# A change to a kernel

A Trainium2 kernel in raw Bass. Each change is traced through the code before it is run; then its result is given, and at the end why.

## The inputs

The reference program's inputs, by name, type and shape:

~~~text
x: float32 [2, 512, 1024]
ctx_4096: float32 [2, 1024, 1024]
L0_attn_Wq: float32 [1024, 1024]
L0_attn_Wk: float32 [1024, 256]
L0_attn_Wv: float32 [1024, 256]
L0_attn_Wo: float32 [1024, 1024]
L0_xattn_x1_scale: float32 [1]
L0_xattn_x1_zp: float32 [1]
L0_xattn_x2_scale: float32 [1]
L0_xattn_x2_zp: float32 [1]
L0_ffn_weight: float32 [1024, 1024]
L0_ffn_bias: float32 [1024]
~~~

## The kernel

This version passes the check below. Parts that the changes do not touch are left out, as marked.

~~~python
from contextlib import ExitStack
import numpy as np
import concourse.bass as bass
import concourse.mybir as mybir
F32 = mybir.dt.float32
F16 = mybir.dt.float16
I16 = mybir.dt.int16
U8 = mybir.dt.uint8
ALU = mybir.AluOpType
ACT = mybir.ActivationFunctionType
AX = mybir.AxisListType
P = 128
B, T, D = 2, 512, 1024
S2 = 1024
HEADS, KV, DH = 32, 8, 32
HG = HEADS // KV
HALF = DH // 2
KT = D // P
TT = T // P
NT = B * TT
NG = B * KV
VW = 2 * DH
SLOTS = 7
UNITS = 11
EPS = 1e-5
X_SCALE = 2.0 ** 6
W_SCALE = 2.0 ** 8
QK_SCALE = 2.0 ** 2
V_SCALE = 2.0 ** 4
P_LOG_SCALE = 12 * float(np.log(2.0))
M_UNIT = 2.0 ** 7
MASKED = -60000.0
EXP_SCALE = 1.0 / (QK_SCALE ** 2 * float(np.sqrt(DH)))
MAGIC = 1.5 * 2.0 ** 23
QMAX = 255.0
Q16MIN, Q16MAX, FRAC = -32768.0, 32767.0, 256.0
SEG = [0, 512, 1024, 896]
SCORES = 1280
QK_ROWS = 3 * DH
ST_ROWS = QK_ROWS + 2
def build(nc, x, ctx_in, s1, z1, s2, z2, ffn_wt, ffn_b, weights, rope_t, ident_t, half_t, out):
# ... lines 42 to 45 left out
    NCH = 10
    with ExitStack() as es:
        def sb(name, shape, dt):
            return es.enter_context(nc.sbuf_tensor(name, shape, dt))
        def sem(name):
            return es.enter_context(nc.semaphore(name))
        xT = sb("xT", [P, 2, B * KT, T], F16)
# ... lines 53 to 63 left out
        rope = sb("rope", [P, 2, T], F32)
# ... lines 65 to 75 left out
        dsum = sb("dsum", [P, T // DH, DH], F32)
        dcol = sb("dcol", [P, T // DH], F32)
# ... lines 78 to 90 left out
        osum = dsum[:, :, :].rearrange("p c r -> p (c r)")
# ... lines 92 to 96 left out
        def ph(head):
            return p_high_slots[head % SLOTS]
        def pl(head):
            return p_low_slots[head % SLOTS]
# ... lines 101 to 118 left out
        ps = es.enter_context(nc.psum_tensor("ps", [P, 8, 512], F32))
        st_ps = ps[:, 0:3, :].rearrange("p a n -> p (a n)")
        NUM, DEN, FILL, FLAG = 5, 6, 7, 0
        def mt_ps():
            return ps[0:HG * TT, NUM, 0:P]
        scr = nc.dram_tensor("rope_scratch", (NG + 4, DH, 2, HG, T), F16, kind="Internal").ap()
# ... lines 125 to 136 left out
        proj_done, rope_mul = sem("proj_done"), sem("rope_mul")
# ... lines 138 to 146 left out
        den_rows, den_inv, den_cols = sem("den_rows"), sem("den_inv"), sem("den_cols")
        o_norm = sem("o_norm")
        ot_hi, ot_lo = sem("ot_hi"), sem("ot_lo")
        xres_in = [sem(f"xres_in{i}") for i in range(2)]
        wo_done, wo_added = sem("wo_done"), sem("wo_added")
# ... lines 152 to 169 left out
        FILLED = 5
        def unit(n):
            G, u = divmod(n, UNITS)
            if u < 4:
                return G, 3, (u,)
            if u < 8:
                return G, 2, (u - 4,)
            if u < 10:
                return G, 1, (2 * (u - 8), 2 * (u - 8) + 1)
            return G, 0, tuple(range(HG))
        def ahead(G, i):
            n = UNITS * (G + 1) + FILLED + i
            return (n,) if n < UNITS * NG else ()
        def one(i):
            return bass.ds(i, 1)
        def load_weight(eng, c):
            eng.dma_start(wst[:, c % 2, :, :, :], weights[c]).then_inc(w_in[c % 2], 16)
        def weight_part(c, hl):
            reg, tile = (wkv, 2 * c) if c < 2 else (wq_sb, 2 * (c - 2)) if c < 6 else (wo_sb, 2 * (c - 6))
            return reg[:, hl, tile:tile + 2, :, :].rearrange("p n k c -> p (n k c)")
        def weight_raw(c):
            return wst[:, c % 2, :, :, :].rearrange("p n k c -> p (n k c)")
        def ln_cols(i):
            return slice(*LN_STEPS[i])
        FIRST_SCORES = {(8, 0): (0,), (8, 1): (1,), (9, 0): (2, 3), (9, 1): (4, 5), (10, 0): (6, 7), (10, 1): (8, 9, 10),
                        (11, 1): (11, 12, 13, 14, 15)}
        LN_STEPS = [(0, 2), (2, 4), (4, 6), (6, 8), (0, 4), (4, 6), (6, 7), (7, 8), (0, 4), (4, 6), (6, 8)]
        LN2, LN3 = 4, 8
        def q1_step(t):
            return LN2 + max(0, t - 4 if t > 5 else t // 4)
        def xq_step(t):
            return LN3 + max(0, t // 2 - 1)
        def p_free(eng, head):
            if head >= SLOTS:
                eng.wait_ge(pv_done, (head - SLOTS) // HG + 1)
        def two_banks(at):
            return ps[:, at:at + 2, :]
        def ctx_acc(t):
            return two_banks(4 if t < TT or t % 2 else 6)
        def ffn_acc(t):
            return two_banks(4 if t % 2 else 6)
        def fw_slot(i):
            return stage[:, i, :] if i < 4 else fw_tiles[:, i - 4, :] if i < 6 else extra if i == 6 else tmp[:, 0, :]
        def fw_bits(k):
            return vbits[:, k, :] if k < 4 else fbits[:, k - 4, :]
        def ft_bank(t):
            return 1 + t % 3
        def ft_dst(t, hl):
            b = t // TT
            return xT[:, hl, KT * b:KT * b + KT, P * (t % TT):P * (t % TT) + P]
        def ft_bits(t):
            return ps[:, ft_bank(t), :].bitcast(I16).rearrange("p (k n) -> p k n", k=KT)
        def half(h):
            return slice(512 * h, 512 * h + 512)
        def flat(ap):
            return ap.rearrange("p a n -> p (a n)")
        @block.sync
        def _(sp):
            for t in range(TT):
                sp.dma_start(xin[:, t, :], x_tiles[:, t, :]).then_inc(xin_in[t], 16)
            for c in range(2):
                load_weight(sp, c)
            sp.dma_start(rope[:, :, :], rope_t.rearrange("s p t -> p s t")).then_inc(const_in, 16)
            sp.dma_start(halves[:, :, :], half_t.rearrange("s p t -> p s t")).then_inc(const_in, 16)
            for i, v in enumerate((s1, s2, z1, z2)):
                sp.dma_start(qs[:, i:i + 1], v.rearrange("(a n) -> a n", a=1).broadcast_to([P, 1])).then_inc(par_in, 16)
            for t in range(TT):
                sp.wait_ge(xt_done, 2 * t + 2)
                sp.dma_start(xin[:, t, :], x_tiles[:, TT + t, :]).then_inc(xin_in[t], 16)
            def to_scratch(n):
                for hl, made in enumerate((rope_hi, rope_lo)):
                    sp.wait_ge(made, n + 1)
                    sp.dma_start(scr[n, :, hl, :, :], xhl[n % 2][:, hl, :]).then_inc(scr_written[n % 2], 16)
            def from_scratch(n, to, slot, parts):
                sp.wait_ge(scr_written[n % 2], 32 * (n // 2 + 1))
                if n >= 2:
                    sp.wait_ge(stack_ready[n % 2], 48 * (n // 2))
                for part, hl in enumerate(parts):
                    sp.dma_start(to[DH * part:DH * part + DH, slot:slot + HG, :], scr[n, :, hl, :, :]).then_inc(stack_ready[n % 2], 16)
            def k_stack(n):
                from_scratch(n, kstack, HG * n, (0, 0, 1))
            def q_stack(n):
                from_scratch(n, qstack, (n - 4) % KV * HG, (0, 1, 0))
# ... lines 253 to 258 left out
            def maxima(G):
                sp.wait_ge(mrow_ready, G + 1)
                for hl in range(2):
                    row = QK_ROWS + hl
                    sp.dma_start(qstack[row:row + 1, bass.ds(G % KV * HG, HG), :], mrow[:, hl, :]).then_inc(mrow_in, 16)
            def residual_b0(c):
                sp.dma_start(xres[:, c % 2, :], x_tiles[:, c // 2, 512 * (c % 2):512 * (c % 2) + 512]).then_inc(xres_in[c % 2], 16)
# ... lines 266 to 292 left out
            def ffn_tile(i):
                sp.dma_start(fw_slot(i), ffn_tiles[:, i, :]).then_inc(stage_in[i], 16)
            def residual(c):
                sp.wait_ge(wo_added, c - 1)
                sp.dma_start(xres[:, c % 2, :], x_tiles[:, c // 2, 512 * (c % 2):512 * (c % 2) + 512]).then_inc(xres_in[c % 2], 16)
            def output_tile(t):
                sp.wait_ge(out_dve, t + 1)
                sp.dma_start(out_tiles[:, t, :], ffn_out[t % 4]).then_inc(out_written[t % 4], 16)
# ... lines 301 to 320 left out
        def _(act):
            act.dma_start(ident[:, :], ident_t).then_inc(ident_in, 16)
            def rstd(i):
                act.wait_ge(var_ready, i + 1)
                cols = ln_cols(i)
                nc.scalar.activation(rt[:, 1, cols], rt[:, 0, cols], ACT.Sqrt).then_inc(std_ready, 1)
            def xt_high(t):
                for h in range(2):
                    act.wait_ge(xt_done, 2 * t + h + 1)
                    dst = xT[:, 0, KT * (t // TT) + 4 * h:KT * (t // TT) + 4 * h + 4, P * (t % TT):P * (t % TT) + P]
                    nc.scalar.activation(dst, ps[:, 2 * (t % 2) + h, :].rearrange("p (k n) -> p k n", k=4),
                                         ACT.Copy).then_inc(xt_hi, 1)
            def weight_high(c):
                act.wait_ge(w_in[c % 2], 16 * (c // 2 + 1))
                nc.scalar.activation(weight_part(c, 0), weight_raw(c), ACT.Copy, scale=W_SCALE).then_inc(w_hi, 1)
            def next_weight(c):
                if c + 2 < NCH:
                    act.wait_ge(w_lo, c + 1)
                    load_weight(act, c + 2)
            def v_high(t):
                act.wait_ge(v_done, t + 1)
                nc.scalar.activation(vext[:, t % TT, KV * (t // TT):KV * (t // TT) + KV, 0:DH],
                                     ps[:, 4 + t % 2, 0:256].rearrange("p (k d) -> p k d", k=KV), ACT.Copy,
                                     scale=V_SCALE / (X_SCALE * W_SCALE)).then_inc(v_hi, 1)
            def normalise(t):
                act.wait_ge(norm_ready, t // 2 + 1)
                nc.scalar.activation(xin[:, t % TT, :], xin[:, t % TT, :], ACT.Identity, scale=rt[:, 4, t:t + 1],
                                     bias=rt[:, 5, t:t + 1]).then_inc(xn_ready, 1)
            def rope_high(n):
                act.wait_ge(rope_x, n + 1)
                if n >= 2:
                    act.wait_ge(scr_written[n % 2], 32 * (n // 2))
                nc.scalar.activation(xhl[n % 2][:, 0, :], rx, ACT.Copy).then_inc(rope_hi, 1)
            rstd(0)
            normalise(0)
# ... lines 356 to 394 left out
            def exp(G, j):
                act.wait_ge(st_done, G * 4 + (j + 1))
                if G or j >= 2:
                    act.wait_ge(pl_done[(j + 2) % HG], G + (j >= 2))
                nc.scalar.activation(ebuf[:, j % 2, :], st_ps[:, 0:SCORES], ACT.Exp, scale=EXP_SCALE,
                                     bias=P_LOG_SCALE).then_inc(e_done, 1)
            def p_high(G, j):
                act.wait_ge(e_done, G * 4 + (j + 1))
                p_free(act, HG * G + j)
                nc.scalar.activation(ph(HG * G + j), ebuf[:, j % 2, :], ACT.Copy).then_inc(ph_done, 1)
            def ot_high(G):
                act.wait_ge(o_norm, G + 1)
                nc.scalar.activation(xT[:, 0, G, :], osum, ACT.Copy).then_inc(ot_hi, 1)
            rope_high(10)
            rope_high(11)
            act.wait_ge(w_lo, NCH)
            def ctx(i, e, visit):
                act.wait_ge(ctx_in[e], visit)
                if not (isinstance(visit, int) and visit == 16):
                    act.wait_ge(ctx_done, i - 1)
                nc.scalar.activation(bytes8[:, e, :], ctx_st[:, e, :], ACT.Identity, scale=qs[:, 5:6],
                                     bias=qs[:, 3:4]).then_inc(ctx_byte, 1)
            for G in range(NG):
                g = G - KV
                if g == 0:
                    act.wait_ge(par_ready, 1)
                exp(G, 0)
                p_high(G, 0)
                exp(G, 1)
                p_high(G, 1)
                if g >= 1:
                    ctx(g * 2 - 2, 0, g * 16)
                if 1 <= G <= KV:
                    rope_high(G + 11)
                exp(G, 2)
                p_high(G, 2)
                if G:
                    ot_high(G - 1)
                exp(G, 3)
                p_high(G, 3)
                if g >= 1:
                    ctx(g * 2 - 1, 1, g * 16)
            ot_high(NG - 1)
            def ln_q1(t):
                act.wait_ge(norm_ready, q1_step(t) + 1)
                if t < 2:
                    act.wait_ge(ctx_done, 15 + t)
                else:
                    act.wait_ge(q1_done, t - 1)
                nc.scalar.activation(bytes8[:, t % 2, :], x1[:, t, :], ACT.Identity, scale=rt[:, 4, t:t + 1],
                                     bias=rt[:, 5, t:t + 1]).then_inc(ln_affine, 1)
            def ln_xq(t):
                act.wait_ge(norm_ready, xq_step(t) + 1)
                if t == 0:
                    act.wait_ge(fw_int, 5)
                elif t >= 2:
                    act.wait_ge(ft_done, t - 1)
                nc.scalar.activation(xq16[:, t % 2, :], x1[:, t, :], ACT.Identity, scale=rt[:, 4, t:t + 1],
                                     bias=rt[:, 5, t:t + 1]).then_inc(xq_ready, 1)
            def q1_total(t):
                act.wait_ge(q1_done, t + 1)
                if t:
                    act.wait_ge(q1_sum, t)
                nc.scalar.activation(junk, q1[:, t % 2, :], ACT.Copy, accum_out=ra[:, 0, t:t + 1]).then_inc(q1_sum, 1)
            def q1t_copy(t):
                act.wait_ge(q1t_done, t + 1)
                b, tt = t // TT, t % TT
                nc.scalar.activation(xT[:, 0, KT * b:KT * b + KT, P * tt:P * tt + P],
                                     ps[:, 0, :].bitcast(F16).rearrange("p (k n) -> p k n", k=KT),
                                     ACT.Copy).then_inc(q1t_out, 1)
            def weight_int_high(k):
                if k == 0:
                    act.wait_ge(wo_done, 2 * NT)
                act.wait_ge(fw_int, k + 1)
                nc.scalar.activation(ffT[:, 0, k, :], fw_bits(k), ACT.Copy).then_inc(fw_hi, 1)
            def ft_high(t):
                act.wait_ge(ft_done, t + 1)
                nc.scalar.activation(ft_dst(t, 0), ft_bits(t), ACT.Copy).then_inc(ft_hi, 1)
            def acc_shift(t):
                act.wait_ge(acc_done, t + 1)
                if t == 0:
                    act.wait_ge(fw_lo, KT)
                if t >= 2:
                    act.wait_ge(out_biased, t - 1)
                nc.scalar.activation(acc16[:, t % 2, :], flat(ffn_acc(t)), ACT.Identity, scale=1.0 / FRAC,
                                     bias=qs[:, 13:14]).then_inc(acc_floor, 1)
            def acc_shift_half(h):
                t = NT - 1
                act.wait_ge(acc_done, t + 1 + h)
                if h == 0:
                    act.wait_ge(out_biased, t - 1)
                nc.scalar.activation(acc16[:, t % 2, half(h)], ffn_acc(t)[:, h, :], ACT.Identity, scale=1.0 / FRAC,
                                     bias=qs[:, 13:14]).then_inc(acc_floor, 1)
# ... lines 488 to 554 left out
        def _(dve):
            steps = [0]
            def link(ins):
                steps[0] += 1
                ins.then_inc(dve_step, 1)
                dve.wait_ge(dve_step, steps[0])
            def scalars():
                dve.wait_ge(par_in, 64)
                link(nc.vector.reciprocal(qs[:, 4:6], qs[:, 0:2]))
                link(nc.vector.tensor_scalar(qs[:, 6:8], qs[:, 2:4], MAGIC, MAGIC, ALU.add, ALU.subtract))
                link(nc.vector.tensor_scalar(qs[:, 6:8], qs[:, 6:8], 0.0, QMAX, ALU.max, ALU.min))
                link(nc.vector.tensor_tensor(qs[:, 8:10], qs[:, 2:4], qs[:, 6:8], ALU.subtract))
                link(nc.vector.memset(qs[:, 13:14], -(FRAC - 1) / (2 * FRAC)))
                link(nc.vector.tensor_tensor(qs[:, 14:15], qs[:, 0:1], qs[:, 1:2], ALU.mult))
                link(nc.vector.tensor_scalar(qs[:, 15:16], qs[:, 9:10], float(S2), None, ALU.mult))
                link(nc.vector.tensor_tensor(qs[:, 16:17], qs[:, 9:10], qs[:, 14:15], ALU.mult))
                link(nc.vector.tensor_scalar(qs[:, 18:19], qs[:, 16:17], -1.0, None, ALU.mult))
                nc.vector.tensor_tensor(qs[:, 17:18], qs[:, 8:9], qs[:, 14:15], ALU.mult).then_inc(par_ready, 1)
            def stats(t, src):
                for h in range(2):
                    link(nc.vector.bn_stats(stat[:, t, h, :], src[:, 512 * h:512 * h + 512]))
                link(nc.vector.bn_aggr(mv[:, t, :], stat[:, t, :, :]))
            def variance(i):
                c = ln_cols(i)
                nc.vector.tensor_scalar(rt[:, 0, c], mv[:, c, 1], EPS, None, ALU.add).then_inc(var_ready, 1)
# ... lines 580 to 593 left out
            def rstd(i, scale):
                variance(i)
                inverse(i, scale)
            def xt_low(t):
                for h in range(2):
                    dve.wait_ge(xt_hi, 2 * t + h + 1)
                    at = (slice(KT * (t // TT) + 4 * h, KT * (t // TT) + 4 * h + 4), slice(P * (t % TT), P * (t % TT) + P))
                    nc.vector.tensor_tensor(xT[:, 1, at[0], at[1]],
                                            ps[:, 2 * (t % 2) + h, :].rearrange("p (k n) -> p k n", k=4),
                                            xT[:, 0, at[0], at[1]], ALU.subtract).then_inc(xt_lo, 1)
            def weight_low(c):
                dve.wait_ge(w_hi, c + 1)
                nc.vector.scalar_tensor_tensor(weight_part(c, 1), weight_raw(c), W_SCALE, weight_part(c, 0), ALU.mult,
                                               ALU.subtract).then_inc(w_lo, 1)
            def v_low(t):
                dve.wait_ge(v_hi, t + 1)
                nc.vector.scalar_tensor_tensor(vext[:, t % TT, KV * (t // TT):KV * (t // TT) + KV, DH:2 * DH],
                                               ps[:, 4 + t % 2, 0:256].rearrange("p (k d) -> p k d", k=KV),
                                               V_SCALE / (X_SCALE * W_SCALE), vext[:, t % TT, KV * (t // TT):KV * (t // TT) + KV, 0:DH],
                                               ALU.mult, ALU.subtract).then_inc(v_lo, 1)
            def rotate(n, tile, ready=None):
                dve.wait_ge(*(ready or (proj_done, n + 1)))
                if not (isinstance(n, int) and n == 0):
                    dve.wait_ge(rope_x, n)
                nc.vector.tensor_tensor(rt1, tile, rope[:, 0, :], ALU.mult)
                nc.vector.tensor_tensor(rt2[0:64, :], tile[64:128, :], rope[64:128, 1, :], ALU.mult)
                nc.vector.tensor_tensor(rt2[64:128, :], tile[0:64, :], rope[0:64, 1, :], ALU.mult).then_inc(rope_mul, 1)
            def scores_max(n):
                G, qt, heads = unit(n)
                if n % UNITS == 0 and G >= 2:
                    dve.wait_ge(mt_done, G - 1)
                dve.wait_ge(s_done, n + 1)
                w = P * (qt + 1)
                nc.vector.reduce_max(mt[:, G % 2, heads[0]:heads[-1] + 1, qt:qt + 1],
                                     ps[:, 3 + n % 2, 0:w * len(heads)].rearrange("p (h n) -> p h n", n=w), AX.X).then_inc(s_max, 1)
            def split_max(G):
                dve.wait_ge(mt_done, G + 1)
                if G:
                    dve.wait_ge(mrow_in, G * 32)
                nc.vector.tensor_scalar(mrow[:, 0, :], mt_ps(), 1.0 / M_UNIT, None, ALU.mult).then_inc(m_hi, 1)
                dve.wait_ge(m_hi, G + 1)
                nc.vector.scalar_tensor_tensor(mrow[:, 1, :], mt_ps(), 1.0 / M_UNIT, mrow[:, 0, :], ALU.mult,
                                               ALU.subtract).then_inc(mrow_ready, 1)
            def sums_inverse(G):
                dve.wait_ge(den_done, G + 1)
                if G:
                    dve.wait_ge(ot_lo, G)
                nc.vector.transpose(osum, ps[:, DEN, :]).then_inc(den_rows, 1)
                dve.wait_ge(den_rows, G + 1)
                nc.vector.reciprocal(dcol[:, :], dsum[:, :, 0]).then_inc(den_inv, 1)
                dve.wait_ge(den_inv, G + 1)
                nc.vector.transpose(osum, dcol[:, :].unsqueeze(2).broadcast_to([P, T // DH, DH])).then_inc(den_cols, 1)
            def heads_norm(G):
                dve.wait_ge(pv_done, G + 1)
                dve.wait_ge(den_cols, G + 1)
                nc.vector.tensor_tensor(osum, ps[:, NUM, :], osum, ALU.mult).then_inc(o_norm, 1)
            def wo_add(c, slot, bank, visit):
                dve.wait_ge(wo_done, c + 1)
                dve.wait_ge(xres_in[slot], visit)
                nc.vector.scalar_tensor_tensor(x1[:, :, :].rearrange("p t (h n) -> p (t h) n", h=2)[:, one(c), :],
                                               ps[:, bank:bank + 1, :], 1.0 / (V_SCALE * W_SCALE),
                                               xres[:, slot:slot + 1, :], ALU.mult, ALU.add).then_inc(wo_added, 1)
            def rotate_b(n):
                rotate(n, ps[:, FILL - n % 2, :])
            def norms(i):
                for t in range(2 * i, 2 * i + 2):
                    dve.wait_ge(xin_in[t % TT], 16 * (t // TT + 1))
                    stats(t, xin[:, t % TT, :])
                rstd(i, X_SCALE)
# ... lines 663 to 695 left out
            for i in FIRST_SCORES[(11, 1)]:
                scores_max(i)
            def ctx(i, e):
                dve.wait_ge(ctx_byte, i + 1)
                nc.vector.tensor_scalar(q2[:, one(i), :], bytes8[:, e:e + 1, :], qs[:, 7:8], None,
                                        ALU.subtract).then_inc(ctx_done, 1)
            def maxes(G, first, last):
                for i in range(first, last):
                    for n in ahead(G, i):
                        scores_max(n)
            for G in range(NG):
                g = G - KV
                if 1 <= G <= KV:
                    rotate(G + 11, ps[:, FILL, :])
                if g >= 1:
                    wo_add(g - 1, (g - 1) % 2, FILL, 16 * ((g - 1) // 2 + 1))
                if g >= 2:
                    ctx(g * 2 - 3, 1)
                maxes(G, 0, 2)
                if G:
                    sums_inverse(G - 1)
                maxes(G, 2, 3)
                if G:
                    heads_norm(G - 1)
                maxes(G, 3, 6)
                if G < NG - 1:
                    split_max(G + 1)
                maxes(G, 6, 7)
                if g >= 1:
                    dve.wait_ge(st_done, G * 4)
                    ctx(g * 2 - 2, 0)
                maxes(G, 7, 11)
            ctx(2 * KV - 3, 1)
            wo_add(7, 1, FILL, 64)
            sums_inverse(NG - 1)
            heads_norm(NG - 1)
            def q1_zero_point(t):
                dve.wait_ge(ln_affine, t + 1)
                if t >= 2:
                    dve.wait_ge(q1t_done, t - 1)
                    dve.wait_ge(q1_sum, t - 1)
                nc.vector.tensor_scalar(q1[:, t % 2, :], bytes8[:, t % 2, :], qs[:, 6:7], None,
                                        ALU.subtract).then_inc(q1_done, 1)
            def columns(b):
                dve.wait_ge(cb_done, b + 1)
                nc.vector.tensor_scalar(cbz[:, b, :], flat(two_banks(3 + b)), qs[:, 15:16], qs[:, 17:18],
                                        ALU.subtract, ALU.mult).then_inc(cb_out, 1)
            def context_add(t):
                dve.wait_ge(xa_done, t + 1)
                dve.wait_ge(xa_prepared, t + 1)
                nc.vector.scalar_tensor_tensor(x1[:, t, :], flat(ctx_acc(t)), qs[:, 14:15], x1[:, t, :],
                                               ALU.mult, ALU.add).then_inc(xa_added, 1)
            def needs_low(b):
                dve.wait_ge(gram_done, b + 1)
                nc.vector.reduce_max(peak[:, b:b + 1], ps[:, FLAG, 0:P * (b + 1)], AX.X).then_inc(peak_done, 1)
                dve.wait_ge(peak_done, b + 1)
                nc.vector.tensor_scalar(ind[:, b:b + 1], peak[:, b:b + 1], 0.0, None, ALU.is_gt).then_inc(ind_ready, 1)
            def set_flag(b):
                dve.wait_ge(ind_sum, b + 1)
                nc.vector.tensor_copy(flag[:, b:b + 1], ps[:, FLAG, 256 + b:257 + b]).then_inc(flag_ready, 1)
            def bias_int():
                dve.wait_ge(bias_in, 16)
                dve.wait_ge(fw_int, 6)
                link(nc.vector.tensor_scalar(bq16, bqm, FRAC, None, ALU.mult))
            def weight_int_low(k):
                dve.wait_ge(fw_hi, k + 1)
                nc.vector.tensor_tensor(ffT[:, 1, k, :], fw_bits(k), ffT[:, 0, k, :], ALU.subtract).then_inc(fw_lo, 1)
            def ft_low(t):
                dve.wait_ge(ft_hi, t + 1)
                nc.vector.tensor_tensor(ft_dst(t, 1), ft_bits(t), ft_dst(t, 0), ALU.subtract).then_inc(ft_lo, 1)
            def layer_bias(t):
                dve.wait_ge(acc_floor, t + 1)
                nc.vector.tensor_tensor(out16[:, t % 2, :], acc16[:, t % 2, :], bq16, ALU.add).then_inc(out_biased, 1)
            def layer_out(t):
                dve.wait_ge(out_biased, t + 1)
                if t >= 4:
                    dve.wait_ge(out_written[t % 4], 16)
                nc.vector.scalar_tensor_tensor(ffn_out[t % 4], out16[:, t % 2, :], 1.0 / FRAC, x1[:, t, :],
                                               ALU.mult, ALU.add).then_inc(out_dve, 1)
            def layer_bias_half(h):
                t = NT - 1
                dve.wait_ge(acc_floor, t + 1 + h)
                nc.vector.tensor_tensor(out16[:, t % 2, half(h)], acc16[:, t % 2, half(h)], bq16[:, half(h)],
                                        ALU.add).then_inc(out_biased, 1)
            def layer_out_half(h):
                t = NT - 1
                dve.wait_ge(out_biased, t + 1 + h)
                if h == 0:
                    dve.wait_ge(out_written[t % 4], 16)
                nc.vector.scalar_tensor_tensor(ffn_out[t % 4][:, half(h)], out16[:, t % 2, half(h)], 1.0 / FRAC,
                                               x1[:, t, half(h)], ALU.mult, ALU.add).then_inc(out_dve, 1)
            def output_add(c):
                wo_add(c, c % 2, FILL - c % 2, 16 * (c // 2 + 1))
            def stats2(t):
                dve.wait_ge(wo_added, 2 * t + 2)
                stats(t, x1[:, t, :])
            def context_stats(t):
                dve.wait_ge(xa_added, t + 1)
                stats(t, x1[:, t, :])
# ... lines 795 to 892 left out
        def _(pool):
            nc.gpsimd.memset(kstack[QK_ROWS:ST_ROWS, :, :], -M_UNIT).then_inc(setup, 1)
            pool.wait_ge(setup, 1)
            def rotated_b(n):
                if n:
                    pool.wait_ge(rope_lo, n)
                pool.wait_ge(rope_mul, n + 1)
                nc.gpsimd.tensor_tensor(rx, rt1, rt2, ALU.add).then_inc(rope_x, 1)
                pool.wait_ge(rope_hi, n + 1)
                nc.gpsimd.tensor_tensor(xhl[n % 2][:, 1, :], rx, xhl[n % 2][:, 0, :], ALU.subtract).then_inc(rope_lo, 1)
            for n in range(12):
                rotated_b(n)
            def rotated_sum(n):
                pool.wait_ge(rope_lo, n)
                pool.wait_ge(rope_mul, n + 1)
                nc.gpsimd.tensor_tensor(rx, rt1, rt2, ALU.add).then_inc(rope_x, 1)
            def rotated_low(n):
                pool.wait_ge(rope_hi, n + 1)
                nc.gpsimd.tensor_tensor(xhl[n % 2][:, 1, :], rx, xhl[n % 2][:, 0, :], ALU.subtract).then_inc(rope_lo, 1)
            def p_low(G, j):
                pool.wait_ge(ph_done, G * 4 + (j + 1))
                nc.gpsimd.tensor_tensor(pl(HG * G + j), ebuf[:, j % 2, :], ph(HG * G + j), ALU.subtract).then_inc(pl_done[j], 1)
            def ot_low(G):
                pool.wait_ge(ot_hi, G + 1)
                nc.gpsimd.tensor_tensor(xT[:, 1, G, :], osum, xT[:, 0, G, :], ALU.subtract).then_inc(ot_lo, 1)
            for G in range(NG):
                if 1 <= G <= KV:
                    rotated_sum(G + 11)
                p_low(G, 0)
                p_low(G, 1)
                if 1 <= G <= KV:
                    rotated_low(G + 11)
                p_low(G, 2)
                p_low(G, 3)
                if G:
                    ot_low(G - 1)
            ot_low(NG - 1)
            steps = [0]
            def link(ins):
                steps[0] += 1
                ins.then_inc(pool_step, 1)
                pool.wait_ge(pool_step, steps[0])
            def corrections(t):
                pool.wait_ge(q1_sum, t + 1)
                link(nc.gpsimd.tensor_tensor(ra[:, 1, t:t + 1], ra[:, 0, t:t + 1], qs[:, 18:19], ALU.mult))
                pool.wait_ge(ln_affine, t + 1)
                link(nc.gpsimd.tensor_scalar(x1[:, t, :], x1[:, t, :], 1.0, ra[:, 1, t:t + 1], ALU.mult, ALU.add))
                pool.wait_ge(cb_out, t // TT + 1)
                nc.gpsimd.tensor_tensor(x1[:, t, :], x1[:, t, :], cbz[:, t // TT, :], ALU.subtract).then_inc(xa_prepared, 1)
            def weight_int(k):
                pool.wait_ge(stage_in[k], 16)
                if k == 0:
                    pool.wait_ge(pv_done, NG)
                if k == 4:
                    pool.wait_ge(ctx_done, 2 * KT)
                nc.gpsimd.tensor_scalar(fw_bits(k), fw_slot(k), FRAC, 0.0, ALU.mult, ALU.add).then_inc(fw_int, 1)
            corrections(0)
            weight_int(0)
# ... lines 951 to 965 left out
        def _(pe):
            mm = nc.tensor.matmul
            def xt(t):
                pe.wait_ge(xn_ready, t + 1)
                for h in range(2):
                    if t >= 2:
                        pe.wait_ge(xt_lo, 2 * (t - 2) + h + 1)
                    for k in range(4):
                        last = nc.tensor.transpose(ps[:, 2 * (t % 2) + h, P * k:P * k + P],
                                                   xin[:, t % TT, P * (4 * h + k):P * (4 * h + k) + P], ident[:, :])
                    last.then_inc(xt_done, 1)
            PAIRS = ((0, 0), (0, 1), (1, 0))
            def project(out_ap, w, b, ks=range(KT)):
                for k in ks:
                    for n, (ws, xs) in enumerate(PAIRS):
                        last = mm(out_ap, w(ws, k), xT[:, xs, KT * b + k, :], start=(k == 0 and n == 0),
                                  stop=(k == KT - 1 and n == 2))
                return last
            def first_k_tile():
                pe.wait_ge(w_hi, 1)
                pe.wait_ge(xt_hi, NT)
                for n, (ws, xs) in enumerate(PAIRS):
                    if n == 1:
                        pe.wait_ge(w_lo, 1)
                        pe.wait_ge(xt_lo, NT)
                    for k in range(KT):
                        last = mm(ps[:, FILL, :], wkv[:, ws, 0, k, :], xT[:, xs, k, :], start=(k == 0 and n == 0),
                                  stop=(k == KT - 1 and n == 2))
                last.then_inc(proj_done, 1)
            def k_tile(n):
                if n >= 2:
                    pe.wait_ge(rope_mul, n - 1)
                project(ps[:, FILL - n % 2, :], lambda s, k: wkv[:, s, n % 2, k, :], n // 2).then_inc(proj_done, 1)
            def v_tile(t):
                pe.wait_ge(w_lo, 2)
                if t >= 2:
                    pe.wait_ge(v_lo, t - 1)
                for k in range(KT):
                    for n, (xs, ws) in enumerate(PAIRS):
                        last = mm(ps[:, 4 + t % 2, 0:256], xT[:, xs, KT * (t // TT) + k, P * (t % TT):P * (t % TT) + P],
                                  wkv[:, ws, 2:4, k, :], start=(k == 0 and n == 0), stop=(k == KT - 1 and n == 2))
                last.then_inc(v_done, 1)
            def scores(n):
                G, qt, heads = unit(n)
                if n % UNITS == 0:
                    pe.wait_ge(stack_ready[G % 2], 48 * (G // 2 + 3))
                if n >= 2:
                    pe.wait_ge(s_max, n - 1)
                w = P * (qt + 1)
                for i, h in enumerate(heads):
                    mm(ps[:, 3 + n % 2, w * i:w * i + w], qstack[0:QK_ROWS, one(G % KV * HG + h), P * qt:P * qt + P],
                       kstack[0:QK_ROWS, one(G), 0:w], start=True, stop=False)
                    last = mm(ps[:, 3 + n % 2, w * i + P * qt:w * i + w], ident_m, mask_s, start=False, stop=True)
                last.then_inc(s_done, 1)
            def max_transpose(G):
                pe.wait_ge(s_max, UNITS * (G + 1))
                if G >= 2:
                    pe.wait_ge(o_norm, G - 1)
                nc.tensor.transpose(mt_ps(), mt[:, G % 2, :, :].rearrange("p h t -> p (h t)"),
                                    ident[:, :]).then_inc(mt_done, 1)
            def scores_t(G, slot, j):
                if j == 0:
                    pe.wait_ge(mrow_in, G * 32 + 32)
                if not (isinstance(G, int) and G == 0 and j == 0):
                    pe.wait_ge(e_done, G * 4 + j)
                for k in range(TT):
                    n = T - P * k
                    mm(st_ps[:, SEG[k]:SEG[k] + n], kstack[0:ST_ROWS, one(G), P * k:P * k + P],
                       qstack[0:ST_ROWS, one(slot + j), P * k:T], start=True, stop=False)
                    last = mm(st_ps[:, SEG[k]:SEG[k] + P], ident_m, mask_st, start=False, stop=True)
                last.then_inc(st_done, 1)
            def values(G, outputs):
                for j in range(HG):
                    pe.wait_ge(pl_done[j], G + 1)
                pe.wait_ge(mrow_ready, min(G + 2, NG))
                if G:
                    pe.wait_ge(o_norm, G)
                else:
                    pe.wait_ge(rope_mul, 12)
                def product(bank, part, weight, first, final):
                    for k in range(TT):
                        n = T - P * k
                        for j in range(HG):
                            last = mm(ps[DH * j:DH * j + DH, bank, P * k:T], weight(k), part(HG * G + j)[:, SEG[k]:SEG[k] + n],
                                      start=(first and k == 0), stop=(final and k == TT - 1))
                    return last
                if not outputs:
                    product(DEN, ph, lambda k: ones_h[:, 0:DH], True, False)
                    product(DEN, pl, lambda k: ones_h[:, 0:DH], False, True).then_inc(den_done, 1)
                    return
                product(NUM, ph, lambda k: vext[:, k, G, 0:DH], True, False)
                product(NUM, ph, lambda k: vext[:, k, G, DH:2 * DH], False, False)
                product(NUM, pl, lambda k: vext[:, k, G, 0:DH], False, True).then_inc(pv_done, 1)
            pe.wait_ge(ident_in, 16)
            for t in range(TT):
# ... lines 1061 to 1074 left out
            for n in range(4, 12):
                pe.wait_ge(w_lo, 2 + (n - 4) // 2 + 1)
                pe.wait_ge(rope_mul, n - 1)
                for half in range(2):
                    last = project(ps[:, FILL - n % 2, :], lambda s, k: wq_sb[:, s, n - 4, k, :], 0, range(4 * half, 4 * half + 4))
# ... lines 1080 to 1085 left out
            def score_units(G, first, last):
                for i in range(first, last):
                    for n in ahead(G, i):
                        scores(n)
            def q_project(g, ks):
                return project(ps[:, FILL:FILL + 1, :], lambda s, k: wq_sb[:, s, one(g), k, :], 1, ks)
            def output(bank, b, t, h, ks):
                for k in ks:
                    for n, (os, ws) in enumerate(PAIRS):
                        last = mm(ps[:, bank, :], xT[:, os, KT * b + k, t], wo_sb[:, ws, 4 * h:4 * h + 4, k, :],
                                  start=(k == 0 and n == 0), stop=(k == KT - 1 and n == 2))
                return last
            def filler(G, k):
                if G < KV:
                    if k == 0:
                        pe.wait_ge(rope_mul, G + 12 if G else 11)
                    last = q_project(G, (k,))
                    if k == KT - 1:
                        last.then_inc(proj_done, 1)
                else:
                    c = G - KV
                    if k == 0:
                        if c:
                            pe.wait_ge(wo_added, c)
                        else:
                            pe.wait_ge(rope_mul, NG + 4)
                            pe.wait_ge(ot_lo, KV - 1)
                    if c == 0 and k == KT - 1:
                        pe.wait_ge(ot_lo, KV)
                    last = output(FILL, 0, slice(P * (c // 2), P * (c // 2) + P), c % 2, (k,))
                    if k == KT - 1:
                        last.then_inc(wo_done, 1)
            def column_sums(b):
                pe.wait_ge(ctx_done, KT * (b + 1))
                if b:
                    pe.wait_ge(cb_out, b)
                    pe.wait_ge(o_norm, NG)
                else:
                    pe.wait_ge(s_max, UNITS * NG)
                for h in range(2):
                    for k in range(KT):
                        last = mm(two_banks(3 + b)[:, h, :], ones_h[:, :], q2[:, KT * b + k, 512 * h:512 * h + 512],
                                  start=(k == 0), stop=(k == KT - 1))
                last.then_inc(cb_done, 1)
# ... lines 1130 to 1145 left out
                filler(G, 2)
                scores_t(G, slot, 3)
                max_transpose(G + 1)
                for i in range(3, 6):
                    filler(G, i)
                    score_units(G, i + 3, i + 4)
                filler(G, 6)
                score_units(G, 9, 11)
                filler(G, 7)
            G = NG - 1
            scores_t(G, G % KV * HG, 0)
            filler(G, 0)
            filler(G, 1)
            scores_t(G, G % KV * HG, 1)
            values(G - 1, False)
            filler(G, 2)
            values(G - 1, True)
            scores_t(G, G % KV * HG, 2)
            for i in range(3, 6):
                filler(G, i)
            scores_t(G, G % KV * HG, 3)
            for i in range(6, 8):
                filler(G, i)
            column_sums(0)
            values(NG - 1, False)
            values(NG - 1, True)
            def q1t(t):
                pe.wait_ge(q1_done, t + 1)
                if t:
                    pe.wait_ge(q1t_out, t)
                for k in range(KT):
                    last = nc.tensor.transpose(ps[:, 0, :].bitcast(F16)[:, P * k:P * k + P],
                                               q1[:, t % 2, P * k:P * k + P], ident_h)
                last.then_inc(q1t_done, 1)
            def context(t):
# ... lines 1181 to 1184 left out
                elif t == TT:
                    pe.wait_ge(wo_added, 2 * NT)
                else:
                    pe.wait_ge(xa_added, t if t < TT else t - 1)
                for k in range(KT):
                    for h in range(2):
# ... lines 1191 to 1193 left out
            def xqt(t):
                pe.wait_ge(xq_ready, t + 1)
                if t >= 3:
                    pe.wait_ge(ft_lo, t - 2)
                bits = xq16[:, t % 2, :].bitcast(F16)
                for k in range(KT):
                    last = nc.tensor.transpose(ps[:, ft_bank(t), :].bitcast(F16)[:, P * k:P * k + P],
                                               bits[:, P * k:P * k + P], ident_h)
                last.then_inc(ft_done, 1)
            def gram(b, low, last=False):
                for i in range(KT):
                    g = mm(ps[:, FLAG, P * b:P * b + P], low(i), low(i), start=(gram_steps[b] == 0 and i == 0),
                           stop=(last and i == KT - 1))
                gram_steps[b] += 1
                if last:
                    g.then_inc(gram_done, 1)
            def gram_weight(k):
                if k == 0:
                    pe.wait_ge(q1t_out, NT)
                pe.wait_ge(fw_lo, k + 1)
                gram(0, lambda i: ffT[:, 1, k, P * i:P * i + P])
            def gram_x(t):
                b, at = t // TT, slice(P * (t % TT), P * (t % TT) + P)
                pe.wait_ge(ft_lo, t + 1)
                gram(b, lambda i: xT[:, 1, KT * b + i, at], last=(t % TT == TT - 1))
            gram_steps = [0, 0]
            def sum_flags(b):
                pe.wait_ge(ind_ready, b + 1)
                mm(ps[:, FLAG, 256 + b:257 + b], ones_h[:, :], ind[:, b:b + 1], start=True, stop=True).then_inc(ind_sum, 1)
            def product(t, k, xs, ws, halves=range(2), **kw):
                b, at = t // TT, slice(P * (t % TT), P * (t % TT) + P)
                for h in halves:
                    last = mm(ffn_acc(t)[:, h, :], xT[:, xs, KT * b + k, at], ffT[:, ws, k, 512 * h:512 * h + 512], **kw)
                return last
            def high_products(t, halves=range(2)):
                pe.wait_ge(ft_lo, t + 1)
                if t == 0:
                    pe.wait_ge(fw_lo, KT)
                if t >= 2:
                    pe.wait_ge(acc_floor, t - 1)
                else:
                    pe.wait_ge(xa_added, NT - 1 + t)
                for k in range(KT - 1):
                    product(t, k, 0, 0, halves, start=(k == 0), stop=False)
            def low_products(t, low, halves=range(2)):
                if t % TT == 0:
                    pe.wait_ge(flag_ready, t // TT + 1)
                    low.append(pe.value_load(flag[0:1, t // TT:t // TT + 1]))
                with pe.If(low[-1] > 0):
                    for k in range(KT):
                        for xs, ws in ((0, 1), (1, 0), (1, 1)):
                            product(t, k, xs, ws, halves, start=False, stop=False)
                product(t, KT - 1, 0, 0, halves, start=False, stop=True).then_inc(acc_done, 1)
            def output_b1(c):
                pe.wait_ge(wo_added, max(c - 1, 8))
                t = P * (c // 2 - TT)
                if c == 8:
                    pe.wait_ge(ot_lo, NG - 1)
                    output(FILL, 1, slice(t, t + P), 0, range(KT - 1))
                    pe.wait_ge(ot_lo, NG)
                    output(FILL, 1, slice(t, t + P), 0, (KT - 1,)).then_inc(wo_done, 1)
                else:
                    output(FILL - c % 2, 1, slice(t, t + P), c % 2, range(KT)).then_inc(wo_done, 1)
# ... lines 1257 to 1326 left out
def rope_tables():
    inv = 1.0 / 500000.0 ** (np.arange(0, DH, 2, dtype=np.float32) / np.float32(DH))
    freqs = np.arange(T, dtype=np.float32)[:, None] * inv.astype(np.float32)[None, :]
    cos, sin = np.cos(freqs).T, np.sin(freqs).T
    c = np.float32(QK_SCALE / (X_SCALE * W_SCALE))
    out = np.zeros((2, 2, HALF, HG, T), np.float32)
    out[0] = cos[:, None] * c
    out[1, 0] = sin[:, None] * c
    out[1, 1] = -sin[:, None] * c
    return out.reshape(2, P, T)
def constant_halves():
    eye = np.eye(P, dtype=np.float16)
    row, col = np.arange(P)[:, None], np.arange(P)[None, :]
    return np.stack([eye, eye * np.float16(M_UNIT), np.where(col > row, MASKED, 0.0).astype(np.float16),
                     np.where(row > col, MASKED, 0.0).astype(np.float16)])
INPUTS = ["x", "ctx_4096", "L0_xattn_x1_scale",
          "L0_xattn_x1_zp", "L0_xattn_x2_scale", "L0_xattn_x2_zp", "L0_ffn_weight", "L0_ffn_bias"]
def packed_weights(inputs):
    wq, wk, wv, wo = (np.asarray(inputs["L0_attn_W" + n]) for n in "qkvo")
    def chunks(w, halves_first):
        tiles = w.reshape(KT, P, -1, P)
        if halves_first:
            tiles = tiles.reshape(KT, P, -1, HG, 2, HALF).transpose(0, 1, 2, 4, 5, 3).reshape(KT, P, -1, P)
        return tiles.transpose(2, 1, 0, 3).reshape(-1, 2, P, KT, P).transpose(0, 2, 1, 3, 4)
    return np.ascontiguousarray(np.concatenate([chunks(wk, True), chunks(wv, False), chunks(wq, True), chunks(wo, False)]))
def kernel(**inputs):
# ... lines 1353 to 1361 left out
    aps = [nc.dram_tensor("in_" + n, a.shape, mybir.dt.from_np(a.dtype), kind="ExternalInput").ap() for n, a in arrays.items()]
    out = nc.dram_tensor("out", (B, T, D), F32, kind="ExternalOutput").ap()
# ... lines 1364 to 1367 left out
~~~

## The check

Each version is built for the chip and then run in the instruction-level simulator with its race detector on. The run must end, and the outputs must be finite and agree with the reference within bounds. A version can fail by a data race, a semaphore race, a deadlock, NaN or inf, wrong values, a read of memory that it has not written, or a refusal by the build. The simulator fills memory that was never written with NaN and refuses most reads of bytes that still belong to an earlier tile.

## Change 1, to the kernel above

~~~diff
--- before.py
+++ after.py
@@ -180,6 +180,8 @@
         def ahead(G, i):
             n = UNITS * (G + 1) + FILLED + i
             return (n,) if n < UNITS * NG else ()
+        def out_sum(G):
+            return osum if G < NG - 1 else rope[:, 0, :]
         def one(i):
             return bass.ds(i, 1)
         def load_weight(eng, c):
@@ -404,7 +406,7 @@
                 nc.scalar.activation(ph(HG * G + j), ebuf[:, j % 2, :], ACT.Copy).then_inc(ph_done, 1)
             def ot_high(G):
                 act.wait_ge(o_norm, G + 1)
-                nc.scalar.activation(xT[:, 0, G, :], osum, ACT.Copy).then_inc(ot_hi, 1)
+                nc.scalar.activation(xT[:, 0, G, :], out_sum(G), ACT.Copy).then_inc(ot_hi, 1)
             rope_high(10)
             rope_high(11)
             act.wait_ge(w_lo, NCH)
@@ -422,18 +424,21 @@
                 p_high(G, 0)
                 exp(G, 1)
                 p_high(G, 1)
-                if g >= 1:
+                if 1 <= g < KV - 1:
                     ctx(g * 2 - 2, 0, g * 16)
                 if 1 <= G <= KV:
                     rope_high(G + 11)
                 exp(G, 2)
                 p_high(G, 2)
-                if G:
+                if 0 < G < NG - 1:
                     ot_high(G - 1)
                 exp(G, 3)
                 p_high(G, 3)
-                if g >= 1:
+                if 1 <= g < KV - 1:
                     ctx(g * 2 - 1, 1, g * 16)
+            ot_high(NG - 2)
+            for e in range(2):
+                ctx(2 * KV - 4 + e, e, 16 * (KV - 1))
             ot_high(NG - 1)
             def ln_q1(t):
                 act.wait_ge(norm_ready, q1_step(t) + 1)
@@ -636,17 +641,17 @@
                                                ALU.subtract).then_inc(mrow_ready, 1)
             def sums_inverse(G):
                 dve.wait_ge(den_done, G + 1)
-                if G:
+                if 0 < G < NG - 1:
                     dve.wait_ge(ot_lo, G)
-                nc.vector.transpose(osum, ps[:, DEN, :]).then_inc(den_rows, 1)
+                nc.vector.transpose(out_sum(G), ps[:, DEN, :]).then_inc(den_rows, 1)
                 dve.wait_ge(den_rows, G + 1)
-                nc.vector.reciprocal(dcol[:, :], dsum[:, :, 0]).then_inc(den_inv, 1)
+                nc.vector.reciprocal(dcol[:, :], out_sum(G).rearrange("p (c r) -> p c r", r=DH)[:, :, 0]).then_inc(den_inv, 1)
                 dve.wait_ge(den_inv, G + 1)
-                nc.vector.transpose(osum, dcol[:, :].unsqueeze(2).broadcast_to([P, T // DH, DH])).then_inc(den_cols, 1)
+                nc.vector.transpose(out_sum(G), dcol[:, :].unsqueeze(2).broadcast_to([P, T // DH, DH])).then_inc(den_cols, 1)
             def heads_norm(G):
                 dve.wait_ge(pv_done, G + 1)
                 dve.wait_ge(den_cols, G + 1)
-                nc.vector.tensor_tensor(osum, ps[:, NUM, :], osum, ALU.mult).then_inc(o_norm, 1)
+                nc.vector.tensor_tensor(out_sum(G), ps[:, NUM, :], out_sum(G), ALU.mult).then_inc(o_norm, 1)
             def wo_add(c, slot, bank, visit):
                 dve.wait_ge(wo_done, c + 1)
                 dve.wait_ge(xres_in[slot], visit)
@@ -707,13 +712,13 @@
                 g = G - KV
                 if 1 <= G <= KV:
                     rotate(G + 11, ps[:, FILL, :])
-                if g >= 1:
-                    wo_add(g - 1, (g - 1) % 2, FILL, 16 * ((g - 1) // 2 + 1))
                 if g >= 2:
                     ctx(g * 2 - 3, 1)
                 maxes(G, 0, 2)
                 if G:
                     sums_inverse(G - 1)
+                if g >= 1:
+                    wo_add(g - 1, (g - 1) % 2, FILL, 16 * ((g - 1) // 2 + 1))
                 maxes(G, 2, 3)
                 if G:
                     heads_norm(G - 1)
@@ -725,10 +730,10 @@
                     dve.wait_ge(st_done, G * 4)
                     ctx(g * 2 - 2, 0)
                 maxes(G, 7, 11)
-            ctx(2 * KV - 3, 1)
             wo_add(7, 1, FILL, 64)
             sums_inverse(NG - 1)
             heads_norm(NG - 1)
+            ctx(2 * KV - 3, 1)
             def q1_zero_point(t):
                 dve.wait_ge(ln_affine, t + 1)
                 if t >= 2:
@@ -914,7 +919,7 @@
                 nc.gpsimd.tensor_tensor(pl(HG * G + j), ebuf[:, j % 2, :], ph(HG * G + j), ALU.subtract).then_inc(pl_done[j], 1)
             def ot_low(G):
                 pool.wait_ge(ot_hi, G + 1)
-                nc.gpsimd.tensor_tensor(xT[:, 1, G, :], osum, xT[:, 0, G, :], ALU.subtract).then_inc(ot_lo, 1)
+                nc.gpsimd.tensor_tensor(xT[:, 1, G, :], out_sum(G), xT[:, 0, G, :], ALU.subtract).then_inc(ot_lo, 1)
             for G in range(NG):
                 if 1 <= G <= KV:
                     rotated_sum(G + 11)
@@ -1095,26 +1100,28 @@
                         last = mm(ps[:, bank, :], xT[:, os, KT * b + k, t], wo_sb[:, ws, 4 * h:4 * h + 4, k, :],
                                   start=(k == 0 and n == 0), stop=(k == KT - 1 and n == 2))
                 return last
-            def filler(G, k):
+            def filler(G, i):
                 if G < KV:
-                    if k == 0:
+                    if i == 0:
                         pe.wait_ge(rope_mul, G + 12 if G else 11)
-                    last = q_project(G, (k,))
-                    if k == KT - 1:
+                    last = q_project(G, (i,))
+                    if i == KT - 1:
                         last.then_inc(proj_done, 1)
-                else:
-                    c = G - KV
-                    if k == 0:
-                        if c:
-                            pe.wait_ge(wo_added, c)
-                        else:
-                            pe.wait_ge(rope_mul, NG + 4)
-                            pe.wait_ge(ot_lo, KV - 1)
-                    if c == 0 and k == KT - 1:
-                        pe.wait_ge(ot_lo, KV)
-                    last = output(FILL, 0, slice(P * (c // 2), P * (c // 2) + P), c % 2, (k,))
-                    if k == KT - 1:
-                        last.then_inc(wo_done, 1)
+                    return
+                if G == KV and i == 0:
+                    return
+                c, k = divmod(KT * (G - KV) + i - 1, KT)
+                if k == 0:
+                    if c:
+                        pe.wait_ge(wo_added, c)
+                    else:
+                        pe.wait_ge(rope_mul, NG + 4)
+                        pe.wait_ge(ot_lo, KV - 1)
+                if c == 0 and k == KT - 1:
+                    pe.wait_ge(ot_lo, KV)
+                last = output(FILL, 0, slice(P * (c // 2), P * (c // 2) + P), c % 2, (k,))
+                if k == KT - 1:
+                    last.then_inc(wo_done, 1)
             def column_sums(b):
                 pe.wait_ge(ctx_done, KT * (b + 1))
                 if b:
@@ -1164,7 +1171,7 @@
             for i in range(3, 6):
                 filler(G, i)
             scores_t(G, G % KV * HG, 3)
-            for i in range(6, 8):
+            for i in range(6, 9):
                 filler(G, i)
             column_sums(0)
             values(NG - 1, False)
~~~

### Trace

**Step 1. The diff by hunk.**
- `out_sum(G)`: `osum` for G up to 14, `rope[:, 0, :]` for G = 15 (NG = 16).
- ACT `ot_high` reads `out_sum(G)`.
- ACT loop: at G = 15, both `ctx` calls and `ot_high(14)` move behind the loop, in the order `ot_high(14)`, `ctx(12)`, `ctx(13)`, `ot_high(15)`.
- DVE `sums_inverse`, `heads_norm`: buffer is `out_sum(G)`; the `ot_lo` wait is dropped for G = 15.
- DVE loop: `wo_add(g - 1, ...)` moves from before `ctx` and `maxes(G, 0, 2)` to after `sums_inverse(G - 1)`. It reads bank FILL (7) and increments `wo_added`.
- DVE tail: `ctx(13, 1)` moves behind `heads_norm(15)`.
- Pool `ot_low` reads `out_sum(G)`.
- PE `filler`: the output chunks shift one filler call later; semaphores `wo_added`, `wo_done`, `ot_lo`, `rope_mul`.
- PE tail: `range(6, 9)` replaces `range(6, 8)`.

**Step 2. Shapes and engines of `out_sum`.** `rope` is `[P, 2, T]` F32, so `rope[:, 0, :]` is `[128, 512]` F32, as `osum` is. The rearranged view `[:, :, 0]` with r = 32 has shape `[128, 16]`, which matches `dcol`. The buffer is in SBUF, which ACT, DVE and Pool may all access. For G = 15 the first transpose writes all 512 columns before `reciprocal` reads them, and `den_rows` ≥ 16 stands between.

**Step 3. Is `rope` still needed when G = 15 writes it?** Its printed compute readers are the `rotate` instructions. The last is `rotate(19, ...)` at G = 8, on DVE itself. The Trainium skill's VectorE page says that the next operation normally starts only after the pipeline has drained, and warns that this is no visibility fence for a read after a write. Here the order is a read followed by a write seven groups later, with many semaphore waits between. A hidden alias such as `extra`, whose definition is left out, cannot be judged.

**Step 4. Does dropping the `ot_lo` wait expose anything?** `sums_inverse(15)` no longer touches `osum`, so `ot_low(14)` may still be reading it. `dcol` is read only by DVE's transpose of G = 14, and DVE has since waited for `den_cols` ≥ 15 in `heads_norm(14)`. The dropped wait protected nothing that G = 15 still overwrites.

**Step 5. ACT order at the end.** The calls behind the loop are `ctx(12, 0, 112)` and `ctx(13, 1, 112)`. The old calls at g = 7 were `ctx(12, 0, 112)` and `ctx(13, 1, 112)`, so the arguments agree. `ctx(12)` waits for `ctx_done` ≥ 11 and `ctx(13)` for ≥ 12. DVE's `ctx(12, 0)` waits for `ctx_byte` ≥ 13, and thus for `ot_high(14)`, which needs `o_norm` ≥ 15 from `heads_norm(14)`. DVE issues `heads_norm(14)` before `ctx(12, 0)`, so this part has no cycle of its own. `ot_low(14)` waits for `ot_hi` ≥ 15 behind `p_low(15, 3)`, which that ACT order also supplies.

**Step 6. The new filler numbering.** `c, k = divmod(8 * (G - 8) + i - 1, 8)`.
- G = 8: i = 0 returns; i = 1 gives (0, 0); i = 7 gives (0, 6).
- G = 9: i = 0 gives (0, 7), which increments `wo_done` to 1; i = 1 gives (1, 0), which waits for `wo_added` ≥ 1.
- G = 12: i = 0 gives (3, 7); i = 1 gives (4, 0), which waits for `wo_added` ≥ 4.
- G = 15: i = 0 gives (6, 7), so `wo_done` = 7; i = 1 gives (7, 0), which waits for `wo_added` ≥ 7; i = 8 gives (7, 7), so `wo_done` = 8.

Every chunk receives k = 0 to 7, and the 64 products are complete. The accumulation in bank 7 starts with `start` at k = 0 and is closed at k = 7, so the numbers are sound in themselves.

**Step 7. Who supplies `wo_added` ≥ 7 at G = 15?** Only `wo_add` increments it, once per call. Calls 0 to 5 come at G = 9 to 14. The seventh is `wo_add(6, 0, FILL, 64)`, at DVE's G = 15. DVE's sequence there is now:
- `ctx(11, 1)`: needs `ctx_byte` ≥ 12, given by ACT at G = 14.
- `maxes(15, 0, 2)`: `ahead` gives n = 181 and 182, not below 176, so nothing.
- `sums_inverse(14)`: begins with `dve.wait_ge(den_done, G + 1)`, that is `den_done` ≥ 15.
- `wo_add(6, ...)`.

So the seventh increment comes only after `den_done` has reached 15.

**Step 8. Who supplies `den_done` ≥ 15?** The increment is at the end of `values(G, False)`, once per group, so the fifteenth is `values(14, False)`. The printed PE tail has G = 15 in this order:

`scores_t(G, ..., 0)`, `filler(G, 0)`, `filler(G, 1)`, `scores_t(G, ..., 1)`, `values(G - 1, False)`.

`filler(15, 1)` waits for `wo_added` ≥ 7. PE's instruction stream stands at that wait, so `values(14, False)` behind it is never issued. DVE stands at `den_done` ≥ 15, so `wo_add(6)` behind it is never issued. This is a cycle: PE waits on DVE's seventh addition, and DVE waits on PE's fifteenth denominator product.

**Step 9. Could anything break the cycle?** `wo_add(7)` would also increment `wo_added`, but it lies after DVE's loop. `values(15, False)` also increments `den_done`, but it lies after `column_sums(0)` on PE. Before the change, `wo_add(6)` stood ahead of `sums_inverse(14)` and needed only `wo_done` ≥ 7, already given by `filler(14, 7)`. The moved call removed that escape. No timing alters this, since both waits are in fixed program order.

**Step 10. Earlier groups.** The PE body for G below 15 up to `filler(G, 2)` is left out. If it has the tail's order, the same stop occurs at G = 9: `filler(9, 1)` waits for `wo_added` ≥ 1, and DVE waits for `den_done` ≥ 9 before `wo_add(0)`. The printed tail suffices without it.

**Step 11. Remaining places.** `column_sums(0)` needs `ctx_done` ≥ 8, reached well before the end. DVE's last `ctx(13, 1)` after `heads_norm(15)` feeds `ctx_done` = 14 only, and `values(15, ...)` does not wait for it. Bank 7 is protected both ways, by `wo_done` for the reader and by `wo_added` for the next writer; that second wait is the one that blocks.

**Step 12. Weighing.** The use of `rope` looks ordered on the printed lines, with a hidden alias as the only open point. The cycle between `filler(15, 1)` and `sums_inverse(14)` holds on every schedule and is met at G = 15 at the latest. The forecast is that the run stops with PE and DVE waiting on each other.

Verdict before the run: it deadlocks (chance of passing: 3 in 100).

### Result

The version deadlocked.

~~~text
DeadlockException: Deadlock detected!
simulate(): machine quiescent with 33 timeline(s) still parked — deadlock:
  core 0 I-2114: parked on SemWait { wait: SyncWait { sync_type: semaphore, id: 145, ant_name: Some("den_done"), wait_mode: sem_ge_imm, wait_value: Some(15), wait_reg: None }, receive_overhead_ns: 11 }
  core 0 I-2788: parked on SemWait { wait: SyncWait { sync_type: semaphore, id: 140, ant_name: Some("ph_done"), wait_mode: sem_ge_imm, wait_value: Some(62), wait_reg: None }, receive_overhead_ns: 35 }
  core 0 I-347: parked on SemWait { wait: SyncWait { sync_type: semaphore, id: 156, ant_name: Some("wo_added"), wait_mode: sem_ge_imm, wait_value: Some(7), wait_reg: None }, receive_overhead_ns: 0 }
  core 0 I-6464: parked on SemWait { wait: SyncWait { sync_type: semaphore, id: 156, ant_name: Some("wo_added"), wait_mode: sem_ge_imm, wait_value: Some(7), wait_reg: None }, receive_overhead_ns: 29 }
[cut]
~~~

## Trying a fix

Steps 7 and 8 found this fault: den_done at 15 is sums_inverse(14) on DVE, and wo_added at 7 includes filler(15, 1) on PE. Moving that filler behind values(14, False) breaks the cycle and keeps the postponed wo_add. The message is cut.

~~~diff
--- before.py
+++ after.py
@@ -1163,7 +1163,7 @@
             scores_t(G, G % KV * HG, 0)
             filler(G, 0)
-            filler(G, 1)
             scores_t(G, G % KV * HG, 1)
             values(G - 1, False)
+            filler(G, 1)
             filler(G, 2)
             values(G - 1, True)
~~~

values(14, False) needs only group 14's pl_done, mrow_ready at 16 and o_norm at 14, so den_done reaches 15, wo_add(6) runs and filler(15, 1) continues. Chunk 7 keeps k = 0 to 7 in order. The run got past groups 9 to 14, so the left-out loop body seems sound. The remaining risk is an alias of rope through a left-out definition such as extra, or an unseen load order on SP. Chance of passing: 77 in 100.

The patched version passed the check.

The run confirms that the moved `filler(G, 1)` cures the fault; the patched version was not run on a chip. The change stays whole, `wo_add` behind `sums_inverse` included. `filler(15, 1)` no longer stands between `scores_t(15, ..., 0)` and `scores_t(15, ..., 1)`, where PE waits for `e_done`; `filler(15, 0)` still does. The forecast's alias of `rope` and load order on SP were guesses at left-out lines; the pass shows no fault from either in the simulator.

## Why change 1 failed

Each engine's stream is in program order, so two waits never end when the increment that each needs lies behind the other. The rule comes from the code. In the passing kernel `wo_add(g - 1, ...)` stood ahead of `sums_inverse(G - 1)`, and that place protected the tail's order on PE. The debugging page of the Trainium skill lists unsatisfiable semaphore waits as a cause of hangs, so a chip would hang too.

The trace in hindsight. The forecast before the run was right. Steps 7 and 8 decided it.

Step 9 says the old `wo_add(6)` "needed only `wo_done` ≥ 7". It also runs `dve.wait_ge(xres_in[slot], visit)`, with visit 64. Step 6 says "the 64 products are complete". There are 64 filler steps of three `mm` each, 192 matmuls.

Step 10 rested on left-out PE lines. The result settles its condition: a stop at 7 means groups 9 to 14 got through, so no stop came at G = 9. The alias doubt of step 3 rested on left-out lines too. The patched version keeps `rope[:, 0, :]`, and the detector reported nothing, which does not settle the chip.

To carry over. When a change moves an increment behind another wait on one engine, or moves a wait ahead of an increment on another, write out the streams side by side, for the loop's groups and for a hand-unrolled tail, and check that no wait stands ahead of an increment on which its own supplier depends.
